# A change to a kernel

A Trainium2 kernel in Tile for eight cores. Each change is traced through the code before it is run; then its result is given, and at the end why.

## The inputs

From the reference program:

~~~python
kernel_name = 'mk_xattn_ffn_d1_seqx_r4_3cdfb0'
~~~

The reference program's inputs, by name, type and shape, before any split over the cores:

~~~text
x: bfloat16 [128, 128, 256]
ctx_1024: bfloat16 [128, 128, 256]
L0_xattn_Wq: bfloat16 [256, 256]
L0_xattn_bq: bfloat16 [256]
L0_xattn_Wk: bfloat16 [256, 256]
L0_xattn_bk: bfloat16 [256]
L0_xattn_Wv: bfloat16 [256, 256]
L0_xattn_bv: bfloat16 [256]
L0_xattn_Wo: bfloat16 [256, 256]
L0_xattn_bo: bfloat16 [256]
L0_ffn_W1: bfloat16 [256, 128]
L0_ffn_b1: bfloat16 [128]
L0_ffn_W2: bfloat16 [128, 8]
L0_ffn_b2: bfloat16 [8]
L0_ffn_expert_W: bfloat16 [8, 256, 256]
L0_ffn_expert_b: bfloat16 [8, 256]
~~~

## The kernel

This version passes the check below.

~~~python
import concourse.tile as tile
import concourse.bass as bass
from concourse import mybir
dt = mybir.dt
F32, F16, BF = dt.float32, dt.float16, dt.bfloat16
A = mybir.AluOpType
AF = mybir.ActivationFunctionType
PSUM = bass.MemoryType.PSUM
DRAM = bass.MemoryType.DRAM
AX = mybir.AxisListType
NG = 8
GS = 2
NT = GS * 128
EPS = 1e-5
def input_shard_spec():
    sh = (("core_a", "core_b", "hbm"), None, None)
    return {"x": sh, "ctx_1024": sh}
def kernel(tc, ins, outs):
    nc = tc.nc
    V, S, P, T = nc.vector, nc.scalar, nc.gpsimd, nc.tensor
    x, ctx, out = ins["x"], ins["ctx_1024"], outs[0]
    W = lambda k: ins[k][:]
    with (
        tc.tile_pool(name="const", bufs=1) as cp,
        tc.tile_pool(name="io", bufs=1) as io,
        tc.tile_pool(name="work", bufs=2) as wk,
        tc.tile_pool(name="ps", bufs=1, space=PSUM) as psp,
        tc.tile_pool(name="dram", bufs=2, space=DRAM) as dp,
    ):
        S.preload_act_table_set("natural_log_exp_and_others")
        BANKS = {"a": 3, "s": 4, "f": 1}
        def ps(shape=(128, 512), d=F32, name="ps", tag="a"):
            return psp.tile(list(shape), d, name=name, tag=tag, bufs=BANKS[tag])
        def xload(eng, src, g, name):
            t = io.tile([128, GS, 256], BF, name=f"{name}{g}")
            eng.dma_start(out=t[:], in_=src[GS * g:GS * g + GS].rearrange("n t d -> t n d"))
            return t
        def wload(eng, key, name):
            t = cp.tile([128, 2, W(key).shape[1]], BF, name=name)
            eng.dma_start(out=t[:], in_=W(key).rearrange("(k p) n -> p k n", p=128))
            return t
        xs, cs = [xload(nc.sync, x, 0, "x")], [xload(nc.scalar, ctx, 0, "c")]
        wk_ = wload(nc.sync, "L0_xattn_Wk", "wk")
        wq = wload(nc.scalar, "L0_xattn_Wq", "wq")
        cols = cp.tile([128, 2, 2], BF, name="cols")
        for i, k in enumerate(("L0_xattn_bq", "L0_xattn_bk")):
            nc.scalar.dma_start(out=cols[:, i, :], in_=W(k).rearrange("(h p) -> p h", p=128))
        rows = cp.tile([1, 2, 256], BF, name="rows")
        for i, k in enumerate(("L0_xattn_bv", "L0_xattn_bo")):
            nc.scalar.dma_start(out=rows[:, i, :], in_=W(k).rearrange("(o n) -> o n", o=1))
        wv = wload(nc.sync, "L0_xattn_Wv", "wv")
        wo = wload(nc.sync, "L0_xattn_Wo", "wo")
        for g in range(1, 3):
            xs.append(xload(nc.sync, x, g, "x"))
            cs.append(xload(nc.sync, ctx, g, "c"))
        w1 = wload(nc.sync, "L0_ffn_W1", "w1")
        w2 = cp.tile([128, 8], F32, name="w2")
        w2b = cp.tile([128, 8], BF, name="w2b")
        nc.sync.dma_start(out=w2b[:], in_=W("L0_ffn_W2")[:, :])
        b1b = cp.tile([128, 128], BF, name="b1b")
        nc.sync.dma_start(out=b1b[:], in_=W("L0_ffn_b1").partition_broadcast(128))
        b2b = cp.tile([128, 8], BF, name="b2b")
        nc.sync.dma_start(out=b2b[:], in_=W("L0_ffn_b2").partition_broadcast(128))
        eb = cp.tile([16, 256], BF, name="eb")
        V.memset(eb[:], 0.0)
        nc.sync.dma_start(out=eb[0:8], in_=W("L0_ffn_expert_b")[:, :])
        we = cp.tile([128, 2, 8, 256], BF, name="we")
        for k in range(2):
            nc.sync.dma_start(out=we[:, k], in_=W("L0_ffn_expert_W")[:, 128 * k:128 * k + 128, :].rearrange("e p n -> p e n"))
        for g in range(3, NG):
            xs.append(xload(nc.sync, x, g, "x"))
            cs.append(xload(nc.sync, ctx, g, "c"))
        ones = cp.tile([128, 128], F16, name="ones")
        P.memset(ones[:], 1.0)
        idb = cp.tile([128, 128], BF, name="idb")
        P.affine_select(out=idb[:], in_=ones[:], pattern=[[1, 128]], compare_op=A.is_equal, fill=0.0, base=0, channel_multiplier=-1)
        idf = cp.tile([128, 128], F16, name="idf")
        P.affine_select(out=idf[:], in_=ones[:], pattern=[[1, 128]], compare_op=A.is_equal, fill=0.0, base=0, channel_multiplier=-1)
        rvb = cp.tile([128, 128], BF, name="rvb")
        P.affine_select(out=rvb[:], in_=ones[:], pattern=[[1, 128]], compare_op=A.is_equal, fill=0.0, base=-127, channel_multiplier=1)
        seq0 = cp.tile([128, 2 * NT], F16, name="seq0")
        V.memset(seq0[:], 1.0)
        V.memset(seq0[:].rearrange("p (s t) -> p s t", t=128)[:, :, 0:1], 0.0)
        warm = cp.tile([128, 512], BF, name="warm")
        V.memset(warm[:], 0.0)
        meo = cp.tile([128, 2], F32, name="meo")
        pidx = cp.tile([128, 1], dt.int32, name="pidx")
        P.iota(pidx[:], pattern=[[0, 1]], base=0, channel_multiplier=1)
        V.tensor_scalar(out=pidx[:], in0=pidx[:], scalar1=16, scalar2=None, op0=A.bitwise_and)
        V.tensor_scalar(out=meo[:, 1:2], in0=pidx[:], scalar1=1.0 / 16, scalar2=None, op0=A.mult)
        V.tensor_scalar(out=meo[:, 0:1], in0=meo[:, 1:2], scalar1=-1.0, scalar2=1.0, op0=A.mult, op1=A.add)
        cen = cp.tile([128, 2, 128], BF, name="cen")
        V.tensor_scalar(out=cen[:, 0, :], in0=idf[:], scalar1=-1.0 / 256, scalar2=None, op0=A.add)
        V.memset(cen[:, 1, :], -1.0 / 256)
        inv256 = cp.tile([128, 2], F16, name="inv256")
        V.memset(inv256[:], 1.0 / 256)
        rev8 = cp.tile([128, 8], F32, name="rev8")
        P.iota(rev8[:], pattern=[[-1, 8]], base=8, channel_multiplier=0, allow_small_or_imprecise_dtypes=True)
        onr = cp.tile([1, NT], BF, name="onr")
        V.memset(onr[:], 1.0)
        epst = cp.tile([128, 1], F32, name="epst")
        V.memset(epst[:], EPS)
        V.tensor_copy(out=w2[:], in_=w2b[:])
        bias = cp.tile([128, 2, 2], F32, name="bias")
        V.tensor_copy(out=bias[:], in_=cols[:])
        bias1 = cp.tile([128, 2, 2], F32, name="bias1")
        V.tensor_scalar(out=bias1[:], in0=bias[:], scalar1=1.0, scalar2=None, op0=A.add)
        vps = []
        for i in range(3):
            vp = cp.tile([128, GS, 8, 64], F16, name=f"vp{i}")
            P.memset(vp[:], 0.0)
            vps.append(vp)
        w1h = cp.tile([128, 2, 128], F16, name="w1h")
        w1l = cp.tile([128, 2, 128], F16, name="w1l")
        wec = cp.tile([128, 2, 8, 256], F16, name="wec")
        def prep_w1():
            pw = ps(name="pw1", tag="f")
            for m in range(2):
                for k in range(2):
                    T.matmul(pw[:, 128 * m:128 * m + 128], lhsT=cen[:, 0 if k == m else 1, :], rhs=w1[:, k, :], start=(k == 0), stop=(k == 1), skip_group_check=True)
            pv = pw[:, 0:256].rearrange("p (k n) -> p k n", k=2)
            yield
            S.activation(w1h[:], pv, AF.Copy)
            V.tensor_tensor(out=w1l[:], in0=pv, in1=w1h[:], op=A.subtract)
        def prep_we():
            for m in range(2):
                for e in range(0, 8, 2):
                    pw = ps(name="pwe", tag="f")
                    for k in range(2):
                        T.matmul(pw[:], lhsT=cen[:, 0 if k == m else 1, :], rhs=we[:, k, e:e + 2, :], start=(k == 0), stop=(k == 1))
                    yield
                    S.activation(wec[:, m, e:e + 2, :], pw[:].rearrange("p (e n) -> p e n", e=2), AF.Copy)
        every = [io.tile([128, 8, GS * 256], BF, name=f"every{g}") for g in range(NG)]
        def store(g):
            ov = out.rearrange("(r g n) t d -> g n t r d", r=8, g=NG)
            ev = every[g][:].rearrange("t r (n d) -> t n r d", n=GS)
            for n in range(GS):
                nc.sync.dma_start(out=ov[g, n], in_=ev[:, n])
        state = [dict() for _ in range(NG)]
        def phase_a(g):
            d = state[g]
            xt, ct = xs[g], cs[g]
            st = wk.tile([128, GS, 6], F32, name="st")
            for n in range(GS):
                V.bn_stats(out=st[:, n, :], in_=xt[:, n, :])
            sm = wk.tile([128, GS, 4], F32, name="sm")
            for n in range(GS):
                V.bn_aggr(out=sm[:, n, 0:2], in_=st[:, n, :])
            S.activation(sm[:, :, 2], sm[:, :, 1], AF.Ln, bias=epst[:])
            S.activation(sm[:, :, 3], sm[:, :, 2], AF.Exp, scale=-0.5)
            xn = wk.tile([128, GS, 256], F16, name="xn")
            for n in range(GS):
                V.tensor_scalar(out=xn[:, n, :], in0=xt[:, n, :], scalar1=sm[:, n, 0:1], scalar2=sm[:, n, 3:4], op0=A.subtract, op1=A.mult)
            yield
            tpc = ps((128, 2, NT), BF, "tpc")
            for n in range(GS):
                for h in range(2):
                    T.transpose(tpc[:, h, 128 * n:128 * n + 128], ct[:, n, 128 * h:128 * h + 128], (rvb if n % 2 else idb)[:])
            cT = wk.tile([128, 2, NT], BF, name="cT")
            S.activation(cT[:], tpc[:], AF.Copy)
            tpx = ps((128, 2, NT), F16, "tpx")
            for n in range(GS):
                for h in range(2):
                    T.transpose(tpx[:, h, 128 * n:128 * n + 128], xn[:, n, 128 * h:128 * h + 128], idf[:])
            xnT = wk.tile([128, 2, NT], F16, name="xnT")
            V.tensor_copy(out=xnT[:], in_=tpx[:])
            qk = wk.tile([128, 4, NT], F16, name="qk")
            for b, src, w in ((1, cT, wk_), (0, xnT, wq)):
                pq = ps((128, 2, NT), F32, name="pq")
                ee = wk.tile([128, 2, NT], F16, name="ee")
                yield
                for h in range(2):
                    for k in range(2):
                        T.matmul(pq[:, h], lhsT=w[:, k, 128 * h:128 * h + 128], rhs=src[:, k, :], start=(k == 0), stop=(k == 1), skip_group_check=True)
                for h in range(2):
                    S.activation(ee[:, h, :], pq[:, h], AF.Exp, bias=bias[:, b, h:h + 1])
                V.tensor_scalar(out=ee[:], in0=ee[:], scalar1=1.0, scalar2=None, op0=A.min)
                for h in range(2):
                    V.scalar_tensor_tensor(out=qk[:, 2 - 2 * b + h, :], in0=pq[:, h], scalar=bias1[:, b, h:h + 1], in1=ee[:, h, :], op0=A.add, op1=A.max)
            yield
            vp = vps[g % 3]
            pv = ps(name="pv")
            for n in range(GS):
                o = pv[:, 256 * n:256 * n + 256]
                for k in range(2):
                    T.matmul(o, lhsT=cT[:, k, 128 * n:128 * n + 128], rhs=wv[:, k, :], start=(k == 0), stop=False, skip_group_check=True)
                T.matmul(o, lhsT=onr[:, 0:128], rhs=rows[:, 0, :], start=False, stop=True, skip_group_check=True)
            pvv = pv[:].rearrange("p (n r e d) -> p n r e d", n=2, e=2, d=16)
            for e in range(2):
                S.activation(vp[:, :, :, 48 * e:48 * e + 16], pvv[:, :, :, e, :], AF.Copy)
            qp = qk[:, 2:4, :]
            qeo = wk.tile([128, 2, 2, NT], F16, name="qeo")
            for e in range(2):
                V.tensor_scalar(out=qeo[:, :, e, :], in0=qp, scalar1=meo[:, e:e + 1], scalar2=None, op0=A.mult)
            yield
            d.update(xt=xt, vp=vp, qk=qk, qeo=qeo)
            rz = wk.tile([128, 2, NT], F32, name="rz")
            rzf = rz[:].rearrange("p h t -> p (h t)")
            V.tensor_tensor_scan(out=rzf, data0=seq0[:], data1=qp.rearrange("p h t -> p (h t)"), initial=0.0, op0=A.mult, op1=A.add)
            S.activation(rzf, rzf, AF.Ln)
            S.activation(rzf, rzf, AF.Exp, scale=-1.0)
            d.update(rz=rz)
        def phase_b(g):
            d = state[g]
            xt = d["xt"]
            vp = d["vp"]
            qk = d["qk"]
            qeo = d["qeo"]
            sa = wk.tile([128, 4, 2, 2, 2, 64], F16, name="sa")
            sd = wk.tile([128, 4, 2, 2, 64], F16, name="sd")
            pa = [ps(name=f"pa{r}", tag="s") for r in range(4)]
            for n in range(GS):
                for h in range(2):
                    for r in range(4):
                        q0 = 32 * r
                        T.matmul(
                            pa[r][:, 256 * n + 128 * h:256 * n + 128 * h + 128],
                            lhsT=qk[q0:q0 + 32, h, 128 * n:128 * n + 128],
                            rhs=qeo[q0:q0 + 32, h, :, 128 * n + 64:128 * n + 128],
                            start=True, stop=True, tile_position=(q0, 0), skip_group_check=True)
            for r in range(4):
                S.activation(sa[:, r].rearrange("p m h e t -> p (m h e t)"), pa[r][:], AF.Copy)
            for rr in range(0, 4, 2):
                for m in range(2):
                    vv = sa[:, rr:rr + 2, m].rearrange("p r h e t -> p r (h e) t")
                    if m == 0:
                        P.affine_select(out=vv, in_=vv, pattern=[[0, 2], [0, 4], [1, 64]], compare_op=A.is_ge, fill=0.0, base=64, channel_multiplier=-1)
                    else:
                        P.affine_select(out=vv, in_=vv, pattern=[[0, 2], [0, 4], [1, 64]], compare_op=A.is_ge, fill=0.0, base=-63, channel_multiplier=1)
            yield
            pd = [ps(name=f"pd{r}", tag="s") for r in range(4)]
            for n in range(GS):
                bp = 64 * n
                for h in range(2):
                    for r in range(4):
                        q0 = 32 * r
                        T.matmul(
                            pd[r][bp:bp + 64, 128 * h:128 * h + 128],
                            lhsT=qk[q0:q0 + 32, h, 128 * n + bp:128 * n + bp + 64],
                            rhs=qeo[q0:q0 + 32, h, :, 128 * n:128 * n + 64],
                            start=True, stop=True, tile_position=(q0, bp), skip_group_check=True)
            for r in range(4):
                S.activation(sd[:, r].rearrange("p h e t -> p (h e t)"), pd[r][:, 0:256], AF.Copy)
            for n in range(GS):
                v = sd[64 * n:64 * n + 64].rearrange("p r h e t -> p (r h e) t")
                P.affine_select(out=v, in_=v, pattern=[[0, 16], [1, 64]], compare_op=A.is_ge, fill=0.0, base=-63 * n, channel_multiplier=2 * n - 1)
            yield
            oT = wk.tile([128, 2, GS, 128], F16, name="oT")
            av = [ps(name=f"av{i}", tag="s") for i in range(2)]
            for n in range(GS):
                for h in range(2):
                    for e in range(2):
                        for r in range(4):
                            T.matmul(
                                av[n][32 * r:32 * r + 32, 128 * h + 64:128 * h + 128],
                                lhsT=vp[:, n, 4 * h + r, 32 * e:32 * e + 32],
                                rhs=sa[:, r, n, h, e, :],
                                start=(e == 0), stop=(e == 1), tile_position=(0, 32 * r), skip_group_check=True)
            yield
            for h in range(2):
                for e in range(2):
                    for n in range(2):
                        bp = 64 * n
                        for r in range(4):
                            T.matmul(
                                av[n][32 * r:32 * r + 32, 128 * h:128 * h + 64],
                                lhsT=vp[bp:bp + 64, n, 4 * h + r, 32 * e:32 * e + 32],
                                rhs=sd[bp:bp + 64, r, h, e, :],
                                start=(e == 0), stop=(e == 1), tile_position=(bp, 32 * r), skip_group_check=True)
            for n in range(GS):
                zv = d["rz"][:].rearrange("p h (n t) -> p h n t", t=128)[:, :, n, :]
                V.tensor_tensor(out=oT[:, :, n, :], in0=av[n][:, 0:256].rearrange("p (h t) -> p h t", h=2), in1=zv, op=A.mult)
            yield
            x1 = ps((128, 2, NT), F32, name="x1")
            for h in range(2):
                for k in range(2):
                    T.matmul(x1[:, h], lhsT=wo[:, k, 128 * h:128 * h + 128], rhs=oT[:, k].rearrange("p n t -> p (n t)"), start=(k == 0), stop=False, skip_group_check=True)
                T.matmul(x1[:, h], lhsT=rows[:, 1, 128 * h:128 * h + 128], rhs=onr[:], start=False, stop=False, skip_group_check=True)
                for n in range(GS):
                    T.matmul(x1[:, h, 128 * n:128 * n + 128], lhsT=xt[:, n, 128 * h:128 * h + 128], rhs=idb[:], start=False, stop=(n == GS - 1), skip_group_check=True)
            x1h = wk.tile([128, 2, NT], F16, name="x1h", bufs=3)
            x1l = wk.tile([128, 2, NT], F16, name="x1l")
            sq = wk.tile([128, 2, NT], BF, name="sq")
            S.activation(x1h[:], x1[:], AF.Copy)
            S.activation(sq[:], x1[:], AF.Square)
            V.tensor_tensor(out=x1l[:], in0=x1[:], in1=x1h[:], op=A.subtract)
            d.update(x1h=x1h, x1l=x1l, sq=sq)
        def phase_r(g):
            d = state[g]
            x1h = d["x1h"]
            x1l = d["x1l"]
            sq = d["sq"]
            pst = ps(name="pst")
            for n in range(GS):
                for j, src in enumerate((x1h, sq)):
                    for k in range(2):
                        T.matmul(pst[:, 2 * n + j:2 * n + j + 1], lhsT=src[:, k, 128 * n:128 * n + 128], rhs=inv256[:, 0:1], start=(k == 0), stop=(k == 1), skip_group_check=True)
            s2 = wk.tile([128, 6, GS], F32, name="s2")
            ms = wk.tile([128, GS, 2], F32, name="ms")
            V.tensor_copy(out=ms[:], in_=pst[:, 0:2 * GS].rearrange("p (n j) -> p n j", j=2))
            V.tensor_tensor(out=s2[:, 0], in0=ms[:, :, 0], in1=ms[:, :, 0], op=A.mult)
            V.tensor_tensor(out=s2[:, 1], in0=ms[:, :, 1], in1=s2[:, 0], op=A.subtract)
            V.tensor_scalar(out=s2[:, 1], in0=s2[:, 1], scalar1=0.0, scalar2=None, op0=A.max)
            S.activation(s2[:, 2], s2[:, 1], AF.Ln, bias=epst[:])
            S.activation(s2[:, 3], s2[:, 2], AF.Exp, scale=0.5)
            S.activation(s2[:, 4], s2[:, 2], AF.Exp, scale=-0.5)
            dg = wk.tile([128, GS, 128], F16, name="dg")
            for n in range(GS):
                V.tensor_scalar(out=dg[:, n, :], in0=idf[:], scalar1=s2[:, 3, n:n + 1], scalar2=None, op0=A.mult)
            yield
            pz1 = ps((128, NT), F32, name="pz1")
            for i, (w, src) in enumerate(((w1h, x1h), (w1l, x1h), (w1h, x1l))):
                for k in range(2):
                    T.matmul(pz1[:], lhsT=w[:, k, :], rhs=src[:, k, :], start=(i == 0 and k == 0), stop=False, skip_group_check=True)
            T.matmul(pz1[:], lhsT=b1b[:], rhs=dg[:].rearrange("p n t -> p (n t)"), start=False, stop=True, skip_group_check=True)
            hh = wk.tile([128, NT], F32, name="hh")
            S.activation(hh[:], pz1[:], AF.Relu)
            yield
            plg = ps(name="plg")
            for n in range(GS):
                T.matmul(plg[:, 8 * n:8 * n + 8], lhsT=hh[:, 128 * n:128 * n + 128], rhs=w2[:], start=True, stop=True, skip_group_check=True)
            lg = wk.tile([128, GS, 8], F32, name="lg")
            wt = wk.tile([128, GS, 8], F32, name="wt")
            mx = wk.tile([128, 2, GS], F32, name="mx")
            go = wk.tile([128, GS, 16], F16, name="go")
            b3 = lambda ap: ap.unsqueeze(2).to_broadcast([128, GS, 8])
            V.tensor_tensor(out=lg[:], in0=b2b[:].unsqueeze(1).to_broadcast([128, GS, 8]), in1=b3(s2[:, 3]), op=A.mult)
            V.tensor_tensor(out=lg[:], in0=plg[:, 0:8 * GS].rearrange("p (n e) -> p n e", e=8), in1=lg[:], op=A.add)
            V.tensor_reduce(out=mx[:, 0], in_=lg[:], axis=AX.X, op=A.max)
            V.tensor_tensor(out=wt[:], in0=lg[:], in1=b3(mx[:, 0]), op=A.is_ge)
            V.tensor_tensor(out=wt[:], in0=wt[:], in1=rev8[:].unsqueeze(1).to_broadcast([128, GS, 8]), op=A.mult)
            V.tensor_reduce(out=mx[:, 1], in_=wt[:], axis=AX.X, op=A.max)
            V.tensor_tensor(out=go[:, :, 0:8], in0=wt[:], in1=b3(mx[:, 1]), op=A.is_equal)
            V.tensor_tensor(out=go[:, :, 8:16], in0=go[:, :, 0:8], in1=b3(s2[:, 4]), op=A.mult)
            yield
            ptg = ps((128, NT), F16, "ptg")
            for n in range(GS):
                T.transpose(ptg[0:16, 128 * n:128 * n + 128], go[:, n, :], idf[:])
            gt = wk.tile([16, NT], F16, name="gt")
            S.activation(gt[:], ptg[0:16, :], AF.Copy)
            gd = dp.tile([8, NT], F16, name="gd")
            nc.sync.dma_start(out=gd[:], in_=gt[8:16, :])
            gb = wk.tile([128, 8, NT], F16, name="gb")
            nc.sync.dma_start(out=gb[:], in_=gd[:].rearrange("e t -> (e t)").partition_broadcast(128))
            d.update(gt=gt, gb=gb)
        def phase_f(g):
            d = state[g]
            x1h = d["x1h"]
            gt = d["gt"]
            gb = d["gb"]
            pf = ps((128, GS, 256), F32, name="pf", tag="f")
            for n in range(GS):
                mm = T.matmul(pf[:, n], lhsT=gt[:, 128 * n:128 * n + 128], rhs=eb[:], start=(n == 0), stop=False, skip_group_check=True)
                for h in range(2):
                    T.matmul(pf[:, n, 128 * h:128 * h + 128], lhsT=x1h[:, h, 128 * n:128 * n + 128], rhs=idf[:], start=False, stop=False, skip_group_check=True)
            xes = {}
            def mask(e):
                xe = wk.tile([128, 2, 2, NT], F16, name="xp" if e == 6 else "xe", bufs=2 if e == 6 else 5)
                (P if e == 6 else V).tensor_tensor(
                    out=xe[:], in0=x1h[:].unsqueeze(1).to_broadcast([128, 2, 2, NT]),
                    in1=gb[:, e:e + 2].unsqueeze(2).to_broadcast([128, 2, 2, NT]), op=A.mult)
                xes[e] = xe
            mask(6)
            mask(0)
            for e in range(8):
                yield
                if e % 2 == 0 and e < 4:
                    mask(e + 2)
                for n in range(GS):
                    for k in range(2):
                        T.matmul(pf[:, n], lhsT=xes[e - e % 2][:, e % 2, k, 128 * n:128 * n + 128], rhs=wec[:, k, e, :], start=False, stop=(e == 7 and k == 1), skip_group_check=True)
            yield
            ob = wk.tile([128, GS * 256], BF, name="ob")
            S.activation(ob[:], pf[:].rearrange("p n d -> p (n d)"), AF.Copy)
            cc.remote_dma_broadcast_einops(every[g][:], ob[:], remote_sem=cc.sems[g], repeat="R p f -> S p R f")
            cc.wait_inc(cc.sems[g], 16, acquire=[every[g][:]])
            if g > 0:
                store(g - 1)
            if g == NG - 1:
                store(g)
        PERIOD = 12.5
        DUE = (
            (phase_a, (-6.0, 1.0, 3.5, 5.0, 6.5, 8.0)),
            (phase_b, (10.0, 14.0, 17.5, 20.0, 23.5)),
            (phase_r, (27.5, 31.5, 34.0, 37.5)),
            (phase_f, (44.5, 45.6, 46.65, 47.7, 48.75, 49.8, 50.85, 51.9, 52.95, 53.5)),
        )
        def prep():
            yield from prep_w1()
            yield from prep_we()
        with (
            tc.collective(replica_groups=[list(range(8))], shared_outs=[e[:] for e in every], sems=NG) as cc,
            tc.manual_schedule(engines={mybir.EngineType.PE}),
        ):
            todo = [(12.0 + 2.4 * n, 0, 0, None) for n in range(10)]
            for g in range(NG):
                for ph, (_, due) in enumerate(DUE):
                    todo += [(PERIOD * g + t, 1, g, ph) for t in due]
            pw = ps(name="warm", tag="s")
            for _ in range(24):
                T.matmul(pw[:], lhsT=warm[:, 0:128], rhs=warm[:], start=True, stop=True)
            run = {(0, None): prep()}
            for _, _, g, ph in sorted(todo, key=lambda e: e[:3]):
                if (g, ph) not in run:
                    run[g, ph] = DUE[ph][0](g)
                next(run[g, ph], None)
            for gen in run.values():
                for _ in gen:
                    raise AssertionError("a phase has more pieces than due times")
~~~

## The check

Each version is built for the chip and then run in the instruction-level simulator with its race detector on. The run must end, and the outputs must be finite and agree with the reference within bounds. A version can fail by a data race, a semaphore race, a deadlock, NaN or inf, wrong values, a read of memory that it has not written, or a refusal by the build. The simulator fills memory that was never written with NaN and refuses most reads of bytes that still belong to an earlier tile. Tile gives a tile its slot at its first write; tiles of one tag take their slots in the order in which the code first writes them, while other ready work may be reordered; a deadlock over slots is found when the kernel is built.

## Change 1, to the kernel above

~~~diff
--- before.py
+++ after.py
@@ -278,7 +278,7 @@
                 T.matmul(x1[:, h], lhsT=rows[:, 1, 128 * h:128 * h + 128], rhs=onr[:], start=False, stop=False, skip_group_check=True)
                 for n in range(GS):
                     T.matmul(x1[:, h, 128 * n:128 * n + 128], lhsT=xt[:, n, 128 * h:128 * h + 128], rhs=idb[:], start=False, stop=(n == GS - 1), skip_group_check=True)
-            x1h = wk.tile([128, 2, NT], F16, name="x1h", bufs=3)
+            x1h = wk.tile([128, 2, NT], F16, name="x1h", bufs=4)
             x1l = wk.tile([128, 2, NT], F16, name="x1l")
             sq = wk.tile([128, 2, NT], BF, name="sq")
             S.activation(x1h[:], x1[:], AF.Copy)
@@ -378,12 +378,14 @@
                 store(g - 1)
             if g == NG - 1:
                 store(g)
-        PERIOD = 12.5
+        PERIOD = 10.5
+        PACE = (0.75, 0.85, 0.95, 1.0, 1.0, 0.95, 0.87, 0.8)
+        EXPERTS = ((35.0, 9.0), (48.5, 9.0), (62.0, 9.0), (74.5, 9.0), (85.5, 8.0), (95.0, 7.2), (103.0, 6.7), (110.5, 6.0))
         DUE = (
             (phase_a, (-6.0, 1.0, 3.5, 5.0, 6.5, 8.0)),
             (phase_b, (10.0, 14.0, 17.5, 20.0, 23.5)),
             (phase_r, (27.5, 31.5, 34.0, 37.5)),
-            (phase_f, (44.5, 45.6, 46.65, 47.7, 48.75, 49.8, 50.85, 51.9, 52.95, 53.5)),
+            (phase_f, (0.0, 0.12, 0.24, 0.36, 0.48, 0.6, 0.71, 0.82, 0.93, 1.0)),
         )
         def prep():
             yield from prep_w1()
@@ -392,10 +394,11 @@
             tc.collective(replica_groups=[list(range(8))], shared_outs=[e[:] for e in every], sems=NG) as cc,
             tc.manual_schedule(engines={mybir.EngineType.PE}),
         ):
-            todo = [(12.0 + 2.4 * n, 0, 0, None) for n in range(10)]
+            todo = [(8.0 + 2.0 * n, 0, 0, None) for n in range(10)]
             for g in range(NG):
                 for ph, (_, due) in enumerate(DUE):
-                    todo += [(PERIOD * g + t, 1, g, ph) for t in due]
+                    start, pace = EXPERTS[g] if ph == 3 else (PERIOD * g, PACE[g])
+                    todo += [(start + pace * t, 1, g, ph) for t in due]
             pw = ps(name="warm", tag="s")
             for _ in range(24):
                 T.matmul(pw[:], lhsT=warm[:, 0:128], rhs=warm[:], start=True, stop=True)
~~~

### Trace

1. Hunks in order.
   - `x1h` goes from `bufs=3` to `bufs=4`: pool `wk`, tag `x1h`, SBUF only.
   - `PERIOD` goes from 12.5 to 10.5. New `PACE` scales phases a, b and r. New `EXPERTS` gives phase f its (start, length), and the f due times become fractions from 0 to 1.
   - Prep pieces move from 12.0 + 2.4n to 8.0 + 2.0n. The `todo` loop uses start + pace * t.
   - The last three items change the order in which pieces are issued. That affects PSUM tags `a` (3 banks), `s` (4) and `f` (1), and every two-slot tag of `wk`.

2. `x1h` space. One slot is 2*256*2 = 1024 bytes per partition. Rough KiB totals: `io` 8+8+64 = 80, `const` about 35, and `wk` about 71 (`xe` 10, `sa` 8, `gb` 8, all others 4 or less). The sum is about 186, while the Trainium skill's SBUF page gives about 208 usable. The margin is far above 5 KiB.

3. Piece counts. `phase_a` has five yields: one after `xn`, two in the loop, one before `vp`, one after `qeo`. That makes 6 pieces for 6 times. `phase_b` has 5 pieces for 5 times, and `phase_r` 4 for 4. `phase_f` has 8 yields in the loop plus one, so 10 pieces for 10 fractions. Prep has 1+8 yields, 10 pieces for 10 times. The `AssertionError` is not raised.

4. Does a phase read `state[g]` before it is filled? The last a piece is at 10.5g+8p and the first b piece at 10.5g+10p. The last b piece is at 23.5p and the first r piece at 27.5p. Phase f has its own start, so it needs the last r piece at 10.5g+37.5p:
   - g0 28.1 against 35; g1 42.4 against 48.5; g2 56.6 against 62; g3 69.0 against 74.5;
   - g4 79.5 against 85.5; g5 88.1 against 95; g6 95.6 against 103; g7 103.5 against 110.5.

   Each `d["gb"]` and `d["gt"]` therefore exists and is written earlier in the traced order.

5. Are the prepared weights written before they are read? `w1h` and `w1l` are written in prep piece 2, at 10.0. The first reader is r piece 2 of g0 at 0.75*31.5 = 23.6. `wec` has its last write in prep piece 10, at 26.0, and the first f piece of g0 is at 35.0. Both orders hold, and Tile turns them into waits.

6. Tag `f`, one bank. PE order is manual, so a second tile opened before the first closes would deadlock. Prep ends at 26. The f spans are 35–44, 48.5–57.5, 62–71, 74.5–83.5, 85.5–93.5, 95–102.2, 103–109.7 and 110.5–116.5. None overlap. Within prep, `pw1` is read in piece 2 before `pwe` is written, and each `pwe` is read before the next. In `pf` only n=0 has start, on its first matmul; n=1 finds its bits cleared, and no other tile enters that bank until the evacuation.

7. Tag `s`, four banks: `pa` takes four, `pd` four, `av` two. `av[n]` is first written in b piece 3 and last read in b piece 4. If `pa` of g+1 came between those, `pa2` would wait for an `av` bank whose remaining matmuls lie later on PE, which would be a deadlock. Piece 4 of g (10.5g+20p) against piece 1 of g+1 (10.5(g+1)+10p'):
   - g0 15.0 against 19.0; g1 27.5 against 30.5; g2 40.0 against 41.5; g3 51.5 against 52.0;
   - g4 42+20 = 62.0 against g5 52.5+9.5 = 62.0, a tie;
   - g5 52.5+19 = 71.5 against g6 63+8.7 = 71.7; g6 63+17.4 = 80.4 against g7 73.5+8 = 81.5.

8. The tie at 62.0. Could rounding put g5 first? The double for 0.95 is about 4.4e-17 low, so the product with 10.0 is 4.4e-16 below 9.5. Spacing there is 1.8e-15, so it rounds to 9.5. Even if it did not, adding 52.5 has spacing 7e-15 and gives 62.0 exactly. `sorted(todo, key=lambda e: e[:3])` then compares 1 with 1 and g 4 with 5, so g4 goes first. Phase f of g2 also sits at 62.0, goes ahead of both, and uses tag `f`. Piece 4 of g4 contains the `V.tensor_tensor` that reads `av`, so the banks can be released before `pa` of g5 needs them.

9. Tag `a`, three banks. `tpc`, `tpx`, `pq`, `pv`, `x1`, `pst`, `pz1`, `plg` and `ptg` are each written and fully read within one piece. `pq` is named before its yield but takes its slot only at its first write after it. No `a` bank stays held across a piece, so reordering pieces cannot make a cycle there, provided the readers' output slots come free.

10. Output slots of `wk`: the first write for g+2 must follow the last read for g.
   - `qk`: last read in b piece 2, next first write in a piece 3. g0 10.5 against 24.3; g3 45.5 against 55.8; g5 65.8 against 76.3.
   - `rz`: last read in b piece 4, next write in a piece 6. g3 51.5 against 60.1; g4 62 against 70.0; g5 71.5 against 79.9.
   - `cT`, `xnT`, `ee`, `sa`, `sd`, `oT`, `x1l`, `sq`, `s2`, `dg`, `hh` and `go` live for less than one period of 10.5 each, with two slots.
   - `gt` and `gb`: written in r piece 4, and `gb` last read by `mask(4)` in f piece 4 at start+0.36*length. g0 38.2 against 56.6; g2 65.2 against 79.5; g3 77.7 against 88.1; g4 88.4 against 95.6; g5 97.6 against 103.5.

11. `x1h`, four slots: written in b piece 5, last read by `mask(4)`. g0 38.2 against g4 65.5; g1 51.7 against g5 74.8; g2 65.2 against g6 83.4; g3 77.7 against g7 92.3. `xe` has three tiles per f phase and five slots, and f phases do not overlap. `xp` needs one and has two.

12. `vps[g % 3]` is rewritten in a piece 5 of g+3. For g0 that is 31.5+6.5 = 38 against a last read at 15; for g4 it is 73.5+5.2 = 78.7 against 62. The right group's values are read.

13. Collectives. Phase f still runs g = 0 to 7 in order. Each g has its own `every[g]` and `cc.sems[g]`, and `store(g - 1)` follows the wait of g-1. No semaphore is shared or counted differently. `ob` is handled by Tile with two slots as its uses come in order. No new operand or instruction form appears, and the arithmetic is untouched.

14. Weighing. The change only reorders independent pieces and adds a small buffer. The riskiest place is `pa` of g5 against `av` of g4, at equal time 62.0; the sort key `e[:3]` closes it by putting g4 first. Slot lifetimes, producer order and space all hold. Remaining doubt is a slot cycle on non-PE queues that the printed code does not show. The forecast is a pass.

Verdict before the run: it passes the check (chance of passing: 90 in 100).

### Result

The version passed the check.

## Why change 1 passed

A near version deadlocked:

~~~text
concourse.bass_interp.DeadlockException: Deadlock detected!
Tile pf_2568 (needed by I-2569, InstMatmult from kernel.py::353) is waiting for a slot of tag 'f' of pool 'ps' (bufs=1); all of that tag's slots are held by pf_2384.
If the tiles on a line above must be live at the same time, raise bufs= for their tag or give some of them another tag.
Core 0, ins I-2570, InstMatmult from kernel.py::355 deadlocked waiting for instruction I-2569, InstMatmult from kernel.py::353 to start in instruction I-2570
Core 0, ins I-2571, InstMatmult from kernel.py::355 deadlocked waiting for instruction I-2569, InstMatmult from kernel.py::353 to start in instruction I-2571
[cut]
~~~

From that version to this one:

~~~diff
--- before.py
+++ after.py
@@ -381,9 +381,10 @@
         PERIOD = 10.5
         PACE = (0.75, 0.85, 0.95, 1.0, 1.0, 0.95, 0.87, 0.8)
+        EXPERTS = ((35.0, 9.0), (48.5, 9.0), (62.0, 9.0), (74.5, 9.0), (85.5, 8.0), (95.0, 7.2), (103.0, 6.7), (110.5, 6.0))
         DUE = (
             (phase_a, (-6.0, 1.0, 3.5, 5.0, 6.5, 8.0)),
             (phase_b, (10.0, 14.0, 17.5, 20.0, 23.5)),
             (phase_r, (27.5, 31.5, 34.0, 37.5)),
-            (phase_f, (44.5, 45.6, 46.65, 47.7, 48.75, 49.8, 50.85, 51.9, 52.95, 53.5)),
+            (phase_f, (0.0, 0.12, 0.24, 0.36, 0.48, 0.6, 0.71, 0.82, 0.93, 1.0)),
         )
         def prep():
@@ -397,5 +398,6 @@
             for g in range(NG):
                 for ph, (_, due) in enumerate(DUE):
-                    todo += [(PERIOD * g + PACE[g] * t, 1, g, ph) for t in due]
+                    start, pace = EXPERTS[g] if ph == 3 else (PERIOD * g, PACE[g])
+                    todo += [(start + pace * t, 1, g, ph) for t in due]
             pw = ps(name="warm", tag="s")
             for _ in range(24):
~~~

The place most likely to break is tag `f`, which has one PSUM bank (`BANKS` gives `"f": 1`). `pf` is first written in piece 1 of `phase_f`, gets its e = 7 matmuls in piece 9 and is read by `S.activation(ob[:], ...)` in piece 10. PE keeps traced order under `tc.manual_schedule`, so the next group's piece 1 must sort after this group's piece 9.

The near version timed phase f by `PERIOD * g + PACE[g] * t`. Group 4's piece 9 then falls at 42 + 52.95 = 94.95, but group 5's piece 1 falls at 52.5 + 0.95 * 44.5 = 94.775. On PE the new `pf` waits for a bank whose last matmuls stand behind it. The message names that wait: `pf_2568` needs a slot of tag `f`, held by `pf_2384`. It does not print the groups; 4 and 5 are the likely pair, being the first overlap.

`EXPERTS` with `start, pace = EXPERTS[g] if ph == 3 else (PERIOD * g, PACE[g])` separates the spans: group 4 ends at 93.5 and group 5 starts at 95.0. The tightest gaps are 0.8 each: group 5 to group 6, 102.2 to 103.0, and group 6 to group 7, 109.7 to 110.5. The slot rule comes from the message and the check's text; the order comes from the code. The extra `x1h` slot is not what holds: by the due times three would suffice (not run).

On a chip. No chip run of this version is shown, and a pass in the simulator leaves that open.

The trace in hindsight. The forecast was right. Step 6 decided it: it named the one-bank hazard and listed all eight f spans without overlap, which is exactly what the near version's deadlock turns on. Steps 7 and 8 closed the second narrow place, tag `s` at the tie of 62.0, by the sort key. The pass settles the doubt left in step 14 about a slot cycle on the other queues. It also bears out step 2, which rested on rough totals with a wide margin, since the build accepted the tiles.

To carry over. When hand-set due times fix PE order, recompute for every group when a single-slot tile's last matmul falls and compare it with the next group's first write, above all where a per-group pace shrinks the spacing.
